# A change to a kernel

A Trainium2 kernel in raw Bass. Each change is traced through the code before it is run; then its result is given, and at the end why.

## The inputs

From the reference program:

~~~python
kernel_name = 'mk_gnn_preln_d4_gnn_r8_c3aec7'
~~~

The reference program's inputs, by name, type and shape:

~~~text
x: float32 [1250, 512]
src: int32 [20000]
dst: int32 [20000]
edge_type_2: int32 [20000]
node_vec1: float32 [1250, 1]
L0_gnn_f_w1: float32 [64, 16]
L0_gnn_f_b1: float32 [16]
L0_gnn_f_w2: float32 [16, 16]
L0_gnn_f_b2: float32 [16]
L0_gnn_s1_w: float32 [4, 16, 512]
L0_gnn_s1_b: float32 [4, 512]
L0_gnn_b1_w: float32 [4, 16, 512]
L0_gnn_b1_b: float32 [4, 512]
L0_gnn_wq: float32 [4, 512, 512]
L0_gnn_bq: float32 [4, 512]
L0_gnn_wk: float32 [4, 512, 512]
L0_gnn_bk: float32 [4, 512]
L0_gnn_wv: float32 [4, 512, 512]
L0_gnn_bv: float32 [4, 512]
L0_gnn_wo: float32 [4, 512, 512]
L0_gnn_bo: float32 [4, 512]
L0_gnn_s2_w: float32 [4, 16, 512]
L0_gnn_s2_b: float32 [4, 512]
L0_gnn_b2_w: float32 [4, 16, 512]
L0_gnn_b2_b: float32 [4, 512]
L0_gnn_m_w1: float32 [4, 512, 512]
L0_gnn_m_b1: float32 [4, 512]
L0_gnn_m_w2: float32 [4, 512, 512]
L0_gnn_m_b2: float32 [4, 512]
L1_gnn_wc: float32 [512, 512]
L1_gnn_wn: float32 [512, 512]
L1_gnn_bias: float32 [512]
L2_gnn_basis1: float32 [30, 512, 512]
L2_gnn_att1: float32 [2, 30]
L2_gnn_gate_w1: float32 [2, 512, 1]
L2_gnn_root1: float32 [512, 512]
L2_gnn_bias1: float32 [512]
L2_gnn_basis2: float32 [30, 512, 512]
L2_gnn_att2: float32 [2, 30]
L2_gnn_gate_w2: float32 [2, 512, 1]
L2_gnn_root2: float32 [512, 512]
L2_gnn_bias2: float32 [512]
L3_gnn_label: int32 [1]
L3_gnn_W1_l: float32 [512, 512]
L3_gnn_W1_r: float32 [512, 512]
L3_gnn_b1: float32 [512]
L3_gnn_W2_l: float32 [512, 512]
L3_gnn_W2_r: float32 [512, 512]
L3_gnn_b2: float32 [512]
~~~

## The kernel

This version passes the check below. Parts that the changes do not touch are left out, as marked.

~~~python
from contextlib import ExitStack
import numpy as np
import concourse.bass as bass
from concourse import mybir
F32, F32R, F16, BF16 = mybir.dt.float32, mybir.dt.float32r, mybir.dt.float16, mybir.dt.bfloat16
I32 = mybir.dt.int32
ALU, ACT, AX = mybir.AluOpType, mybir.ActivationFunctionType, mybir.AxisListType
N, D, E = 1250, 512, 20000
P = 125
T = N // P
KD = D // 128
HEADS, BLOCKS, BASES = 4, 4, 30
DH = D // HEADS
COND, FREQS = 16, 32
EC = E // P
BUCKETS = 2 * T
RUNS = 4
PLACE = T * N + 12
GROUP, STEPS = 512, 4
GROUPS = (E + BUCKETS * (GROUP - 1)) // GROUP
SLOTS = GROUPS * STEPS
QUARTER = 314
HALF = 2 * QUARTER
# ... lines 24 to 28 left out
PREP = (10, 20, 30)
# ... lines 30 to 36 left out
        self.slot, self.full, self.reuse, self.emptied = slot, full, reuse, emptied
# ... lines 38 to 47 left out
    def project(h, part=None):
# ... lines 49 to 105 left out
        self.n, self.slot, self.kind, self.h, self.j, self.before = n, n % 2, kind, h, j, before
# ... lines 107 to 123 left out
def build(nc, a, out):
    stack = ExitStack()
    with stack:
        def sem(name):
            return stack.enter_context(nc.semaphore(name))
        def sb_in(ctx):
            return lambda name, shape, dt: ctx.enter_context(nc.sbuf_tensor(name, shape, dt))
# ... lines 131 to 133 left out
        ct2_d = nc.dram_tensor("ct2_d", (N, N), F16, kind="Internal").ap()
        crow_d = nc.dram_tensor("crow_d", (N, N), F16, kind="Internal").ap()
        x = sb("x", [P, T, D], F32)
        yT = sb("yT", [128, KD, N], F32)
        big = sb("big", [128, T * D], F32)
        vrow = big[0:P, :].rearrange("p (t d) -> p t d", d=D)
        hidT = big[:, 0:KD * N].rearrange("p (k n) -> p k n", n=N)
        w = [sb(f"w{s}", [128, KD, D], F32) for s in range(3)]
        ident = sb("ident", [128, 128], F32)
        brow = sb("brow", [P, 3, D], F32)
# ... lines 144 to 150 left out
        zcol = sb("zcol", [128, 1], F32)
# ... lines 152 to 156 left out
        ps = stack.enter_context(nc.psum_tensor("ps", [128, 8 * 512], F32))
# ... lines 158 to 161 left out
        def lin_ps(job, parts, n, c0=0):
            return ps[0:parts, 3072 + 512 * job.slot + c0:3072 + 512 * job.slot + c0 + n]
        def post_ps(job, parts, n, c0=0):
# ... lines 165 to 168 left out
        o_ps = ps[:, 2048:3072]
        o_halves = in_banks(128, 2048)
        def scale_ps(t):
            return ps[0:P, (t % 2) * 1024:(t % 2) * 1024 + D]
        def turn_ps(t):
            return ps[:, (t % 2) * 1024 + 512:(t % 2) * 1024 + 1024].rearrange("p (k n) -> p k n", k=KD)
        lin_full = sem("lin_full")
        lin_empty = [sem(f"lin_empty{s}") for s in range(2)]
# ... lines 177 to 189 left out
        bucket_placed = sem("bucket_placed")
        places_zeroed = sem("places_zeroed")
        ct2_out = [sem(f"ct2_out{t}") for t in range(T // 2)]
        ct_ready = sem("ct_ready")
# ... lines 194 to 200 stand in the diff
        silu_ready = sem("silu_ready")
        zexp_ready = sem("zexp_ready")
        var_ready = sem("var_ready")
# ... lines 204 to 209 left out
        x0_ready = sem("x0_ready")
        scale_full = sem("scale_full")
        stage_in = sem("stage_in")
        cw_ready = sem("cw_ready")
# ... lines 214 to 217 left out
        blk_done = sem("blk_done")
# ... lines 219 to 221 left out
        score_full = sem("score_full")
# ... lines 223 to 227 left out
        psum_done = sem("psum_done")
        o_copied = sem("o_copied")
        xbias_done = sem("xbias_done")
# ... lines 231 to 238 stand in the diff
        def per_node_rows(dt, half):
# ... lines 240 to 245 stand in the diff
        fb2 = sk("fb2", [128, 1], F32)
        freq = sk("freq", [2 * FREQS, 1], F32)
        quarter = sk("quarter", [2 * FREQS, 1], F32)
        noise = yT[0:2 * FREQS, 0, :]
        turns = yT[0:2 * FREQS, 1, :]
        whole = yT[0:2 * FREQS, 2, :]
        emb = yT[0:2 * FREQS, 3, :]
# ... lines 253 to 255 left out
        adj = ExitStack()
        sa = sb_in(adj)
        onehot_src = sa("onehot_src", [128, 4, N], F16)
# ... lines 259 to 268 stand in the diff
        key = sa("key", [P, EC], F32)
        bucket_iota = sa("bucket_iota", [P, BUCKETS], F32)
        oh = sa("oh", [P, BUCKETS, EC], F32)[:]
        incl = big[0:P, 0:BUCKETS * EC].rearrange("p (b c) -> p b c", c=EC)
# ... lines 273 to 276 left out
        cnt = sa("cnt", [P, BUCKETS], F32)
        tri = sa("tri", [P, P], F32)
        ones_sq = sa("ones_sq", [P, 128], F32)
        toti = sa("toti", [128, BUCKETS], I32)
        ngr = sa("ngr", [128, BUCKETS], F32)
        egr = sa("egr", [128, BUCKETS], F32)
        base = sa("base", [P, BUCKETS], F32)
        base2 = sa("base2", [P, BUCKETS], F32)
        pos = sa("pos", [P, EC], F32)
        posi = sa("posi", [P, EC], I32)
        ia = sa("ia", [P, EC], I32)
        ib = sa("ib", [P, EC], I32)
# ... lines 289 to 301 stand in the diff
        skip_x = sm("skip_x", [P, T - 1, D], F32)[:]
        sm("qk_hi_end", [P, 5000 - (T - 1) * D], F32)
        lite_ring = sm("lite_ring", [128, 4, D], F32)
# ... lines 305 to 309 left out
        qk_hi = sl("qk_hi", [128, 2, 2, N], F32R)
        qk_lo = sl("qk_lo", [128, 2, 2, N], F32R)
        prob = sl("prob", [P, 3, HALF], F32)
        pacc = sl("pacc", [P, N], F32)
        oT = sl("oT", [128, N], F32)
# ... lines 315 to 321 stand in the diff
        bcol = sl("bcol", [128, 3, KD], F32)
        mxp = sl("mxp", [P, T, 2], F32)
        nmx = sl("nmx", [P, T], F32R)
        mx = sl("mx", [P, T], F32)
        ident_r = sl("ident_r", [P, P + 1], F32R)
        rden = sl("rden", [P, T], F32)
        ones_r = sl("ones_r", [128, 128], F32R)
# ... lines 329 to 332 left out
        so("ct_place", [P, PLACE], F16)
        py = so("py", [P, 2, D], F32)
        pieces = so("pieces", [P, 2, T, D], F32R)
        counts_r = so("counts_r", [P, 2, T, P], F32R)
        ct2 = so("ct2", [P, T, N], F16)
# ... lines 338 to 342 left out
        mixed = [[big[:, r * KD * D:(r + 1) * KD * D].rearrange("p (k n) -> p k n", n=D) for r in range(2)],
                 [w[0], w[1]]]
        gate_row = [big[0:P, 2 * KD * D:2 * KD * D + 2 * D].rearrange("p (r d) -> p r d", d=D), brow[:, 0:2, :]]
# ... lines 346 to 354 left out
        mixed_out = sem("mixed_out")
# ... lines 356 to 383 left out
        def _(sp):
# ... lines 385 to 392 left out
            for layer in range(2):
                for r in range(2):
                    sp.dma_start(gate_rows_d[layer, r, :].rearrange("(k p) -> k p", p=128),
                                 a["gate_w"].rearrange("p (a k r) -> a r k p", a=2, r=2)[layer, r, :, :],
# ... lines 397 to 409 stand in the diff
            sp.dma_start(stage, a["cw1"][0]).then_inc(stage_in, 16)
            def load_block(i):
                sp.dma_start(brow[:], a["brow"][i].partition_broadcast(P)).then_inc(blkc_in, 16)
                sp.dma_start(bcol[:].rearrange("p k c -> p (k c)"), a["bcol"][i]).then_inc(blkc_in, 16)
# ... lines 414 to 419 stand in the diff
                    sp.dma_start(w[s][:], a[name][j].rearrange("(k p) n -> p k n", p=128)).then_inc(w_in[s], 16)
                sp.wait_ge(lin_full, g["v"][-1].full)
                load(0, "wo", i)
                sp.wait_ge(lin_full, g["proj"][HEADS - 1][-1].full)
# ... lines 424 to 438 left out
                sp.wait_ge(lin_full, g["out"][HEADS - 1][-1].full)
                if i + 1 < BLOCKS:
                    load(0, "wv", i + 1)
                sp.wait_ge(cw_ready, at(i, 2, 2))
                sp.dma_start(stage, a["cw1"][i + 1]).then_inc(stage_in, 16)
                if i + 1 < BLOCKS:
                    basis_chunks(4, EARLY)
                    sp.wait_ge(lin_full, g["up"][-1].full)
                    load(1, "wq", i + 1)
                    sp.wait_ge(lin_full, g["down"][0].full)
# ... lines 449 to 451 left out
                    sp.wait_ge(lin_full, g["down"][-1].full)
                    load(2, "wk", i + 1)
                else:
                    sp.wait_ge(cw_ready, 2 * BLOCKS + 1)
# ... lines 456 to 460 left out
                    sp.dma_start(brow[:], a["post_rows"][0:3, :].partition_broadcast(P)).then_inc(post_in, 16)
                    basis_chunks(EARLY, BASES)
                sp.wait_ge(lite_mixed, i + 1)
                sp.dma_start(mixed_d[:, i * 128:(i + 1) * 128, :].rearrange("r p n -> p r n"), lite_acc).then_inc(mixed_out, 16)
            g = plan_post()
            sp.wait_ge(blk_done, 2)
            sp.dma_start(w[2][:], a["wk"][BLOCKS].rearrange("(k p) n -> p k n", p=128)).then_inc(root_in, 16)
            sp.dma_start(att_w[:].rearrange("p r b -> p (r b)"), a["att"][2 * BASES:].partition_broadcast(128)).then_inc(att_in, 16)
            sp.wait_ge(mixed_out, 16 * BLOCKS)
# ... lines 470 to 479 left out
            sp.dma_start(brow[:, 2, :], a["post_rows"][4, :].partition_broadcast(P)).then_inc(rows3_in, 16)
            sp.wait_ge(gate_read, 2 * T)
            sp.dma_start(brow[:, 0, :], a["post_rows"][3, :].partition_broadcast(P)).then_inc(rows3_in, 16)
# ... lines 483 to 487 left out
        def _(pool):
# ... lines 489 to 499 left out
            nc.gpsimd.memset(zcol[:], 0.0)
            nc.gpsimd.iota(gi[:], pattern=[[1, GROUPS + 1]], base=0, channel_multiplier=0,
                           allow_small_or_imprecise_dtypes=True)
            nc.gpsimd.iota(col_iota[:], pattern=[[1, N]], base=1, channel_multiplier=0,
                           allow_small_or_imprecise_dtypes=True)
            for half in range(2):
                rows = slice(half * FREQS, (half + 1) * FREQS)
                nc.gpsimd.drain()
                nc.gpsimd.iota(freq[rows, :], pattern=[[0, 1]], base=1, channel_multiplier=1,
                               allow_small_or_imprecise_dtypes=True)
                nc.gpsimd.memset(quarter[rows, :], 0.25 * half)
# ... lines 511 to 513 left out
            nc.gpsimd.affine_select(out=ident[:], in_=ident[:], compare_op=ALU.not_equal, fill=1.0, base=0,
                                    pattern=[[-1, 128]], channel_multiplier=1)
            nc.gpsimd.affine_select(out=ident16[:], in_=ident16[:], compare_op=ALU.not_equal, fill=1.0, base=0,
# ... lines 517 to 519 left out
            for c in range(EC):
                if c >= 4:
                    pool.wait_ge(edge_placed, c - 3)
# ... lines 523 to 528 stand in the diff
                if g:
                    pool.wait_ge(bucket_placed, g)
                else:
                    pool.wait_ge(places_zeroed, 1)
                nc.gpsimd.tensor_copy(typed[:, bass.ds(place, N // 2)],
                                      run[:, g % RUNS, :].bitcast(I32)).then_inc(bucket_placed, 1)
# ... lines 535 to 550 stand in the diff
                    nc.gpsimd.tensor_tensor(rstd[:, t:t + 1], var[:, t:t + 1], mhalf[:, t:t + 1], ALU.pow).then_inc(tile_rstd, 1)
            for i in range(BLOCKS):
                for half in range(2):
                    tile_powers(2 * i + half)
                    if half == 0:
                        stack_matrices(1, at(i, 32, 32))
                        nc.gpsimd.drain().then_inc(cw_ready, 1)
                    pool.wait_ge(xn_ready, at(i, 2 * T, T * (half + 1)))
                    pool.wait_ge(blkc_in, at(i, 32, 32))
                    nc.gpsimd.tensor_tensor(x[:], x[:], brow[:, 1 + half:2 + half, :].to_broadcast([P, T, D]),
# ... lines 561 to 566 left out
                    if half:
                        stack_matrices(0, at(i, 32, 48))
                        nc.gpsimd.drain().then_inc(cw_ready, 1)
                        continue
                    for h in range(HEADS):
                        for j in range(2 * T):
# ... lines 573 to 579 left out
                            if j % T == 0:
                                nc.gpsimd.tensor_tensor(pacc[:, c0:c0 + nn], prob[:, n % 3, p0:p0 + nn],
                                                        zcol[0:P, :].to_broadcast([P, nn]), ALU.add).then_inc(psum_done, 1)
# ... lines 583 to 591 left out
            def late_load(dst_, src_, job, signal):
                pool.wait_ge(post_full, job.full)
# ... lines 594 to 599 left out
            pool.wait_ge(mixed_out, 16 * BLOCKS)
            pool.wait_ge(blk_done, 2)
            nc.gpsimd.dma_start(ct2[:], count_rows(ct2_d)).then_inc(ct2_in, 16)
# ... lines 603 to 605 left out
            pool.wait_ge(post_full, g["mean1"][-1].full)
# ... lines 607 to 623 left out
        def _(dve):
# ... lines 625 to 661 left out
            dve.wait_ge(lin_full, jt.full)
            V.tensor_scalar(toti[:], lin_ps(jt, 128, BUCKETS), float(GROUP - 1), None,
                            ALU.add).then_inc(lin_empty[jt.slot], 1)
            V.tensor_copy(base[:], lin_ps(jb, P, BUCKETS)).then_inc(lin_empty[jb.slot], 1)
# ... lines 666 to 717 left out
            def first_norm():
# ... lines 719 to 727 left out
                V.tensor_tensor(turns, turns, whole, ALU.subtract)
# ... lines 729 to 740 left out
            def cond_low(n):
                (c0, nn), job = COLS[n], cj[n]
                dve.wait_ge(cond_hi, n + 1)
                V.scalar_tensor_tensor(out=condS[64:128, c0:c0 + nn],
                                       in0=ps[64:128, 3072 + 512 * job.slot:3072 + 512 * job.slot + nn],
                                       scalar=fb2[64:128, :], in1=condS[64:128, c0:c0 + nn].bitcast(F32),
# ... lines 747 to 753 stand in the diff
                V.tensor_tensor(onehot_dst[:, g % 2, :, :], col_iota[:, 0:P].unsqueeze(1).to_broadcast([128, STEPS, P]),
                                es[:, 1, g * STEPS:(g + 1) * STEPS].unsqueeze(2).to_broadcast([128, STEPS, P]), ALU.is_equal)
                for j in range(STEPS):
# ... lines 757 to 759 left out
                    V.tensor_scalar(onehot_src[:, n % 4, :], col_iota[:], es[:, 0, n:n + 1], None, ALU.is_equal).then_inc(onehot_ready, 1)
                if g == PREP[0]:
                    first_norm()
                if g == PREP[2]:
# ... lines 764 to 785 stand in the diff
                V.drain()
                V.bn_aggr(mv[:, t, :], stats[:, t % 2, :])
                V.drain()
# ... lines 789 to 801 left out
            def norm_tiles(k, update, beside=None):
                for t in range(T + 2):
# ... lines 804 to 810 left out
                    if t < T and beside is not None:
                        beside(t)
# ... lines 813 to 822 stand in the diff
                                               in1=qk_hi[:, h % 2, which, c0:c0 + nn].bitcast(F32),
                                               op0=ALU.add, op1=ALU.subtract).then_inc(lin_empty[job.slot], 1)
                def masked_max(h, j):
                    s = SCORES["max", h, j]
                    t, c0 = j // 2, HALVES[j % 2]
                    dve.wait_ge(score_full, at(i, SCORES_PER_BLOCK, s.n + 1))
                    V.tensor_tensor_reduce(out=score_ps(s.slot), in0=score_ps(s.slot), in1=in_quarters(mneg[:, t, c0:c0 + HALF]),
                                           scale=1.0, scalar=-BIG, op0=ALU.add, op1=ALU.max,
                                           accum_out=mxp[:, t, j % 2:j % 2 + 1]).then_inc(max_done, 1)
                def negate_max(h):
                    V.drain()
                    V.tensor_tensor(mx[:], mxp[:, :, 0], mxp[:, :, 1], ALU.max)
# ... lines 835 to 843 stand in the diff
                    V.tensor_scalar(per_in[:], per_in[:], 1.0, None, ALU.max)
# ... lines 845 to 859 stand in the diff
                    V.scalar_tensor_tensor(out=x[:, t, :], in0=lin_ps(job, P, D), scalar=rden[:, t:t + 1],
                                           in1=x[:, t, :], op0=ALU.mult, op1=ALU.add).then_inc(lin_empty[job.slot], 1)
                for h in range(HEADS):
                    if h == 1:
                        dve.wait_ge(xbias_done, at(i, 2, 1))
                    for j in range(2 * T):
                        n = h * 2 * T + j
                        t, c0, nn = j % T, HALVES[j // T], HALF
                        if h + 1 < HEADS:
                            masked_max(h + 1, j)
                        dve.wait_ge(exp_done, at(i, EXPS, n + 1))
                        V.scalar_tensor_tensor(out=prob[:, n % 3, 0:nn], in0=prob[:, n % 3, 0:nn], scalar=BIG,
# ... lines 872 to 874 left out
                    if h + 1 < HEADS:
                        negate_max(h + 1)
                    if h + 2 < HEADS:
                        low_parts(h + 2, 0)
                        low_parts(h + 2, 1)
                    job = g["den"][h]
                    dve.wait_ge(lin_full, job.full)
                    V.tensor_scalar(rden[:], lin_ps(job, P, T), 1.0e-30, None, ALU.max).then_inc(lin_empty[job.slot], 1)
# ... lines 883 to 906 left out
                def add_down(t):
                    job = g["down"][t]
                    dve.wait_ge(lin_full, job.full)
                    V.tensor_tensor(x[:, t, :], x[:, t, :], lin_ps(job, P, D), ALU.add).then_inc(lin_empty[job.slot], 1)
# ... lines 911 to 915 left out
                else:
# ... lines 917 to 921 left out
                    V.drain().then_inc(blk_done, 1)
# ... lines 923 to 944 left out
            def split_rows(jobs, scale, extra):
                for t, job in enumerate(jobs):
                    split[0] += 1
                    dve.wait_ge(first_piece, split[0])
                    if scale is None:
                        V.tensor_tensor(pieces[:, 1, t, :], post_ps(job, P, D), pieces[:, 0, t, :].bitcast(F32),
                                        ALU.subtract).then_inc(post_empty[job.slot], 1)
                    else:
                        V.scalar_tensor_tensor(out=pieces[:, 1, t, :], in0=post_ps(job, P, D), scalar=scale(t),
                                               in1=pieces[:, 0, t, :].bitcast(F32), op0=ALU.mult,
                                               op1=ALU.subtract).then_inc(post_empty[job.slot], 1)
                    V.drain().then_inc(pieces_ready, 1)
                    mix(extra)
            def add_to(rows, t, job, scale=None):
                dve.wait_ge(post_full, job.full)
# ... lines 960 to 995 left out
            for r in range(2):
                split_rows(g["msg", 0, r], lambda t: gate[:, t, r:r + 1], 1)
                for t, job in enumerate(g["agg", 0, r]):
                    if r == 0:
                        dve.wait_ge(post_full, job.full)
                        V.tensor_tensor(agg[:, t, :], post_ps(job, P, D), brow[:, 1, :], ALU.add).then_inc(post_empty[job.slot], 1)
# ... lines 1002 to 1021 left out
            for t in range(T):
                job = g["mean3", 0][t]
                dve.wait_ge(post_full, job.full)
                V.scalar_tensor_tensor(out=agg[:, t, :], in0=post_ps(job, P, D), scalar=per_in[:, t:t + 1],
                                       in1=brow[:, 0, :], op0=ALU.mult, op1=ALU.add).then_inc(post_empty[job.slot], 1)
# ... lines 1027 to 1040 left out
        def _(act):
# ... lines 1042 to 1047 left out
            A.activation(typed[:].bitcast(F32), zcol[0:P, :].to_broadcast([P, PLACE]), ACT.Copy).then_inc(places_zeroed, 1)
            for g in range(GROUPS):
                act.wait_ge(*((group_full, g) if g else (onehot_used, STEPS)))
                if g >= RUNS:
                    act.wait_ge(bucket_placed, g - RUNS + 1)
                A.activation(run[:, g % RUNS, :], ps[0:P, (g % 2) * 1536:(g % 2) * 1536 + N], ACT.Copy).then_inc(run_ready, 1)
                if g + 1 < GROUPS:
                    A.activation(carry[:, (g + 1) % 2, :], ident16[:], ACT.Copy, scale=same[0:P, g:g + 1]).then_inc(carry_ready, 1)
                if g == PREP[0]:
                    act.wait_ge(norm_ready, 1)
                    for t in range(T):
                        A.activation(x[:, t, :], x[:, t, :], ACT.Relu, bias=nmr[:, t:t + 1], scale=rstd[:, t:t + 1]).then_inc(x0_ready, 1)
# ... lines 1060 to 1062 left out
                if g == PREP[1]:
                    for (c0, nn), job in zip(COLS, hj):
                        act.wait_ge(lin_full, job.full)
                        A.activation(z[:, c0:c0 + nn], lin_ps(job, COND, nn), ACT.Identity, bias=fb1[:]).then_inc(lin_empty[job.slot], 1)
                    A.drain()
                    A.activation(zexp, z, ACT.Exp, scale=-1.0).then_inc(zexp_ready, 1)
                if g in COND_AT:
# ... lines 1070 to 1085 stand in the diff
                        act.wait_ge(tile_norm, k * T + t + 1)
                        if t >= 2:
                            act.wait_ge(scaled_ready, k * T + t - 1)
                        A.activation(xn[:, t % 2, :], x[:, t, :], ACT.Identity, bias=nmr[:, t:t + 1],
                                     scale=rstd[:, t:t + 1]).then_inc(xn_ready, 1)
                    if t:
                        act.wait_ge(turn_full, k * T + t)
                        A.activation(yT[:, :, (t - 1) * P:t * P], turn_ps(t - 1)[:, :, 0:P], ACT.Copy).then_inc(turned_ready, 1)
            norm(0)
            for i in range(BLOCKS):
                g = plan_block(walk)
                act.wait_ge(blkc_in, at(i, 32, 32))
                def high_parts(h, part=None):
                    for n in PARTS[part]:
                        job = g["proj"][h][n]
                        which, (c0, nn) = n // 3, COLS[n % 3]
                        act.wait_ge(lin_full, job.full)
                        A.activation(qk_hi[:, h % 2, which, c0:c0 + nn], lin_ps(job, 128, nn), ACT.Identity,
                                     bias=bcol[:, which, h:h + 1]).then_inc(hi_ready, 1)
                def max_row(h):
                    for n, job in enumerate(g["mrow"][h]):
                        t0, t1 = 4 * n, min(4 * n + 4, T)
                        act.wait_ge(lin_full, job.full)
                        A.activation(mrow[0:1, t0 * P:t1 * P].rearrange("o (t n) -> o t n", n=P),
                                     lin_ps(job, 1, (t1 - t0) * (P + 1)).rearrange("o (t n) -> o t n", n=P + 1)[:, :, 0:P],
                                     ACT.Copy).then_inc(lin_empty[job.slot], 1)
                def copy_o(h, half):
                    act.wait_ge(pv_done, at(i, EXPS, h * 2 * T + (half + 1) * T))
                    if h == 0 and half == 0:
                        act.wait_ge(cw_ready, at(i, 2, 2))
                    if h and half == 0:
                        act.wait_ge(lin_full, g["out"][h - 1][-1].full)
# ... lines 1118 to 1126 stand in the diff
                high_parts(1, 0)
# ... lines 1128 to 1133 stand in the diff
                        act.wait_ge(score_full, at(i, SCORES_PER_BLOCK, s.n + 1))
                        if n >= 3:
                            act.wait_ge(pv_done, at(i, EXPS, n - 2))
                            act.wait_ge(psum_done, at(i, EXPS, n - 2))
                        A.activation(in_quarters(prob[:, n % 3, :]), score_ps(s.slot), ACT.Exp, scale=DH ** -0.5).then_inc(exp_done, 1)
# ... lines 1139 to 1151 left out
                for n, job in enumerate(g["up"]):
                    k, (c0, nn) = n % KD, COLS[n // KD]
                    act.wait_ge(lin_full, job.full)
                    A.activation(hidT[:, k, c0:c0 + nn], lin_ps(job, 128, nn), ACT.Relu,
                                 bias=bcol[:, 2, k:k + 1]).then_inc(lin_empty[job.slot], 1)
# ... lines 1157 to 1175 left out
            def convert_counts(counts, gathers, t):
                n = len(converted)
                if n >= 2:
                    act.wait_ge(post_full, converted[n - 2].full)
                A.activation(counts_r[:, n % 2, :, :], counts[:, :, t * P:(t + 1) * P], ACT.Copy).then_inc(counts_ready, 1)
                converted.append(gathers[t])
            def high_parts_and_counts(jobs, counts, gathers, scale=None, rows=None):
                for t in range(2):
                    convert_counts(counts, gathers, t)
                for t, job in enumerate(jobs):
                    act.wait_ge(post_full, job.full)
                    A.activation(pieces[:, 0, t, :], post_ps(job, P, D), ACT.Copy,
                                 scale=1.0 if scale is None else scale(t)).then_inc(first_piece, 1)
# ... lines 1189 to 1215 left out
            high_parts_and_counts(g["msg", 0, 1], ct2, g["agg", 0, 1], lambda t: gate[:, t, 1:2],
                                  rows=(TURN2, agg, ACT.Relu, agg_ready, 0, hidT))
            gate_power(1)
            high_parts_and_counts(g["msg", 1, 0], ct, g["agg", 1, 0], lambda t: gate[:, t, 0:1])
            high_parts_and_counts(g["msg", 1, 1], ct2, g["agg", 1, 1], lambda t: gate[:, t, 1:2],
                                  rows=(NORM3, x, ACT.Relu, *normed(NORM3), yT))
# ... lines 1222 to 1225 left out
        def _(pe):
            mm = nc.tensor.matmul
            walk = Walk()
            def reuse(job):
                if job.reuse is not None:
                    pe.wait_ge(lin_empty[job.slot], job.reuse)
# ... lines 1232 to 1234 left out
            mm(lin_ps(jb, P, BUCKETS), tri[:], cnt[:], start=True, stop=True).then_inc(lin_full, 1)
            mm(lin_ps(jt, 128, BUCKETS), ones_sq[:], cnt[:], start=True, stop=True).then_inc(lin_full, 1)
# ... lines 1237 to 1243 left out
            for g in range(GROUPS):
                if g >= 2:
                    pe.wait_ge(run_ready, g - 1)
                for j in range(STEPS):
                    n = g * STEPS + j
                    pe.wait_ge(onehot_ready, n + 1)
                    for c0, nn in WIDE:
                        last = mm(ps[0:P, (g % 2) * 1536 + c0:(g % 2) * 1536 + c0 + nn], onehot_dst[:, g % 2, j, :],
                                  onehot_src[:, n % 4, c0:c0 + nn], start=(j == 0), stop=(g == 0 and j == STEPS - 1))
                    last.then_inc(onehot_used, 1)
                if g:
                    pe.wait_ge(carry_ready, g)
                    pe.wait_ge(run_ready, g)
                    for c0, nn in WIDE:
                        last = mm(ps[0:P, (g % 2) * 1536 + c0:(g % 2) * 1536 + c0 + nn], carry[:, g % 2, :],
                                  run[:, (g - 1) % RUNS, c0:c0 + nn], start=False, stop=True)
                    last.then_inc(group_full, 1)
                if g == PREP[1]:
                    pe.wait_ge(pre_in, 80)
                    pe.wait_ge(emb_ready, 2)
                    for (c0, nn), job in zip(COLS, hj):
                        reuse(job)
                        mm(lin_ps(job, COND, nn), fw1[:], emb[:, c0:c0 + nn], start=True, stop=True).then_inc(lin_full, 1)
                if g in COND_AT:
                    pe.wait_ge(silu_ready, 1)
                    (c0, nn), job = COLS[COND_AT.index(g)], cj[COND_AT.index(g)]
# ... lines 1270 to 1286 stand in the diff
                    last = mm(lin_ps(job, P, D), lhs[:, k, t * P:(t + 1) * P], weight[:, k, :],
                              start=(k == 0), stop=(k == KD - 1))
                last.then_inc(lin_full, 1)
            def col_product(job, lhs, chunk, weight, m):
                c0, nn = COLS[chunk]
                reuse(job)
                for k in range(KD):
                    last = mm(lin_ps(job, 128, nn), weight[:, k, m * 128:(m + 1) * 128], lhs[:, k, c0:c0 + nn],
                              start=(k == 0), stop=(k == KD - 1))
                last.then_inc(lin_full, 1)
            def norm_scale(k, t):
                ln = k % 2
                mm(scale_ps(t), condS[:, t * P:(t + 1) * P], cw[:, 2 * ln, :], start=True, stop=True).then_inc(scale_full, 1)
            def norm_turn(k, t):
                ln, n = k % 2, k * T + t
# ... lines 1302 to 1304 left out
                for c in range(KD):
                    o = turn_ps(t)[:, c, 0:P + 1]
                    mm(o, cw[:, 2 * ln + 1, c * 128:(c + 1) * 128], condS[:, t * P:(t + 1) * P + 1],
                       start=True, stop=False)
                    last = mm(o[:, 0:P], y[:, t % 2, c * 128:(c + 1) * 128], ident[0:P, 0:P], start=False, stop=True)
                last.then_inc(turn_full, 1)
            def norm_tiles(k, update, product):
                for t in range(T + 3):
                    if t < T:
                        update(t)
                    if t == 0:
                        pe.wait_ge(cw_ready, k + 1)
# ... lines 1317 to 1343 left out
            for i in range(BLOCKS):
# ... lines 1345 to 1350 left out
                def projected(h):
                    for job in g["proj"][h][-2:]:
                        pe.wait_ge(lin_empty[job.slot], job.emptied)
# ... lines 1354 to 1369 left out
                def exp_scores(h, j):
# ... lines 1371 to 1373 left out
                    rows = slice(t * P, (t + 1) * P)
# ... lines 1375 to 1384 left out
                def weighted_values(h, j):
# ... lines 1386 to 1389 left out
                    for b in range(2):
                        last = mm(o_halves[:, b, :], vrow[:, t, h * DH:(h + 1) * DH],
                                  prob[:, n % 3, b * QUARTER:(b + 1) * QUARTER],
                                  start=(t == 0), stop=(t == T - 1))
                    last.then_inc(pv_done, 1)
                def max_row(h):
                    pe.wait_ge(neg_max_ready, at(i, HEADS, h + 1))
                    for n, job in enumerate(g["mrow"][h]):
                        reuse(job)
                        tiles = range(4 * n, min(4 * n + 4, T))
                        for t in tiles:
                            last = mm(lin_ps(job, 1, P + 1, (t - 4 * n) * (P + 1)), nmx[:, t:t + 1], ident_r[:],
                                      start=True, stop=True)
                        last.then_inc(lin_full, 1)
                def row_written(h):
                    for job in g["mrow"][h][-2:]:
                        pe.wait_ge(lin_empty[job.slot], job.emptied)
# ... lines 1407 to 1415 stand in the diff
                project(1, 1)
                max_row(0)
                project(1, 2)
                for job in g["v"][-2:]:
                    pe.wait_ge(lin_empty[job.slot], job.emptied)
                def attended(h, t):
                    job = g["out"][h][t]
                    reuse(job)
                    mm(lin_ps(job, P, D), oT[:, t * P:(t + 1) * P], w[0][:, h, :], start=True, stop=True).then_inc(lin_full, 1)
                for h in range(HEADS):
# ... lines 1426 to 1452 left out
                    last.then_inc(lin_full, 1)
# ... lines 1454 to 1463 left out
                for job in g["up"][-2:]:
                    pe.wait_ge(lin_empty[job.slot], job.emptied)
# ... lines 1466 to 1477 left out
            def post_reuse(job):
                if job.reuse is not None:
                    pe.wait_ge(post_empty[job.slot], job.reuse)
                elif job.slot >= 3:
                    for before in blocks[-1]["down"][-2:]:
                        pe.wait_ge(lin_empty[before.slot], before.emptied)
# ... lines 1484 to 1593 left out
~~~

## The check

Each version is built for the chip and then run in the instruction-level simulator with its race detector on. The run must end, and the outputs must be finite and agree with the reference within bounds. A version can fail by a data race, a semaphore race, a deadlock, NaN or inf, wrong values, a read of memory that it has not written, or a refusal by the build. The simulator fills memory that was never written with NaN and refuses most reads of bytes that still belong to an earlier tile.

## Change 1, to the kernel above

~~~diff
--- before.py
+++ after.py
@@ -194,7 +194,7 @@
         crow_ps_full = sem("crow_ps_full")
         crow_copied = sem("crow_copied")
         mneg_ready = sem("mneg_ready")
-        crow_out = [sem(f"crow_out{s}") for s in range(2)]
+        crow_out = [sem(f"crow_out{s}") for s in range(3)]
         pre_in = sem("pre_in")
         phase_ready = sem("phase_ready")
         emb_ready = sem("emb_ready")
@@ -231,8 +231,7 @@
         out_done = sem("out_done")
         sums_read = sem("sums_read")
         def turned_counts(s):
-            home, n = (yT.rearrange("p k n -> p (k n)"), s) if s < 2 else (big, s - 2)
-            return home[0:P, :].bitcast(F16)[:, n * N:(n + 1) * N]
+            return prob[:].rearrange("p s n -> p (s n)").bitcast(F16)[:, (s % 3) * N:(s % 3 + 1) * N]
         keep = ExitStack()
         sk = sb_in(keep)
         typed = sk("typed", [P, PLACE], I32)
@@ -240,6 +239,7 @@
             return typed[:, half * (PLACE // 2):(half + 1) * (PLACE // 2)].bitcast(dt)[:, 0:T * N].rearrange("p (t n) -> p t n", n=N)
         ct, typed1, mneg = per_node_rows(F16, 0), per_node_rows(F16, 1), per_node_rows(BF16, 1)
         condS = sk("condS", [128, N + 2], F32R)
+        ident16 = sk("ident16", [P, P], F16)
         fw1 = sk("fw1", [2 * FREQS, COND], F32)
         fw2 = sk("fw2", [COND, 128], F32)
         fb1 = sk("fb1", [COND, 1], F32)
@@ -259,10 +259,16 @@
         onehot_dst = sa("onehot_dst", [128, 2, STEPS, P], F16)
         col_iota = sa("col_iota", [128, N], F16)
         run = sa("run", [P, RUNS, N], F16)
+        carry = sa("carry", [P, 2, P], F16)
+        es = sa("es", [128, 2, SLOTS], F32)
+        gi = sa("gi", [128, GROUPS + 1], F32)
+        gcmp = sa("gcmp", [128, GROUPS + 1, BUCKETS], F32)
+        bk = sa("bk", [128, GROUPS + 1], F32)
+        same = sa("same", [128, GROUPS], F32)
+        placef = sa("placef", [128, GROUPS], F32)
+        placei = sa("placei", [128, GROUPS], I32)
         row_hot = sa("row_hot", [P, 4, 128], F16)
         slot_hot = sa("slot_hot", [P, 4, 2, SLOTS], F16)
-        carry = sa("carry", [P, 2, P], F16)
-        ident16 = sa("ident16", [P, P], F16)
         esrc = sa("esrc", [P, EC], I32)
         edst = sa("edst", [P, EC], I32)
         etyp = sa("etyp", [P, EC], I32)
@@ -289,13 +295,6 @@
         ic = sa("ic", [P, EC], I32)
         slot_row = sa("slot_row", [P, EC], F32)
         slot_col = sa("slot_col", [P, EC], F32)
-        gi = sa("gi", [128, GROUPS + 1], F32)
-        gcmp = sa("gcmp", [128, GROUPS + 1, BUCKETS], F32)
-        bk = sa("bk", [128, GROUPS + 1], F32)
-        same = sa("same", [128, GROUPS], F32)
-        placef = sa("placef", [128, GROUPS], F32)
-        placei = sa("placei", [128, GROUPS], I32)
-        es = sa("es", [128, 2, SLOTS], F32)
         adj.close()
         mlp = ExitStack()
         sm = sb_in(mlp)
@@ -315,7 +314,7 @@
         xn = pacc[:, 0:2 * D].rearrange("p (s d) -> p s d", d=D)
         y = prob[:].rearrange("p s n -> p (s n)")[:, 0:2 * D].rearrange("p (s d) -> p s d", d=D)
         skip_x_last = prob[:].rearrange("p s n -> p (s n)")[:, 2 * D:3 * D]
-        junk = prob[:].rearrange("p s n -> p (s n)").bitcast(F16)[:, 0:N]
+        junk = pacc[:].bitcast(F16)[:, 0:N]
         cw = sl("cw", [128, 4, D], F32R)
         stage = oT[:, 0:2 * D].rearrange("p (a d) -> p a d", d=D)
         mrow = sl("mrow", [128, N], F32R)
@@ -397,13 +396,6 @@
                                  allow_slow_non_contiguous=True).then_inc(gate_rows_out, 16)
             sp.wait_ge(payload_ready, 1)
             sp.dma_start(noise, a["node_vec1"].partition_broadcast(2 * FREQS)).then_inc(phase_ready, 16)
-            sp.wait_ge(bucket_placed, GROUPS)
-            for t in range(0, T, 2):
-                sp.dma_start(ct2_d[t * P:(t + 2) * P, :].rearrange("(t p) n -> p t n", p=P),
-                             typed1[:, t:t + 2, :]).then_inc(ct2_out[t // 2], 16)
-            for s in range(T):
-                sp.wait_ge(crow_copied, s + 1)
-                sp.dma_start(crow_d[s * P:(s + 1) * P, :], turned_counts(s)).then_inc(crow_out[0 if s < 2 else 1], 16)
             walk = Walk()
             walk.n = 8
             sp.wait_ge(blk_done, 1)
@@ -414,6 +406,13 @@
                 sp.wait_ge(cw_ready, at(i, 2, 1))
                 sp.dma_start(stage, a["cw2"][i]).then_inc(stage_in, 16)
             load_block(0)
+            sp.wait_ge(bucket_placed, GROUPS)
+            for t in range(0, T, 2):
+                sp.dma_start(ct2_d[t * P:(t + 2) * P, :].rearrange("(t p) n -> p t n", p=P),
+                             typed1[:, t:t + 2, :]).then_inc(ct2_out[t // 2], 16)
+            for s in range(T):
+                sp.wait_ge(crow_copied, s + 1)
+                sp.dma_start(crow_d[s * P:(s + 1) * P, :], turned_counts(s)).then_inc(crow_out[s % 3], 16)
             for i in range(BLOCKS):
                 g = plan_block(walk)
                 def load(s, name, j):
@@ -523,6 +522,14 @@
                 nc.gpsimd.tensor_scalar(row_hot[:, c % 4, :], col_iota[0:P, 0:128], slot_row[:, c:c + 1], None,
                                         ALU.is_equal).then_inc(row_hot_ready, 1)
             nc.gpsimd.drain()
+            def stack_matrices(ln, loads):
+                pool.wait_ge(stage_in, loads)
+                mine = cw[:, 2 * ln:2 * ln + 2, :]
+                nc.gpsimd.tensor_tensor(mine, stage, zcol[:].unsqueeze(1).to_broadcast([128, 2, D]), ALU.add)
+                nc.gpsimd.drain()
+                for rows in (slice(32, 64), slice(96, 128)):
+                    nc.gpsimd.tensor_tensor(mine[rows], stage[rows], mine[rows].bitcast(F32), ALU.subtract)
+                    nc.gpsimd.drain()
             for g in range(GROUPS):
                 pool.wait_ge(run_ready, g + 1)
                 place = pool.value_load(placei[0:1, g:g + 1], min_val=0, max_val=(PLACE + (T - 1) * N) // 2)
@@ -535,16 +542,9 @@
                 if g == PREP[0] - 2:
                     pool.wait_ge(var_ready, 1)
                     nc.gpsimd.tensor_tensor(rstd[:], var[:], mhalf[:], ALU.pow).then_inc(rstd_ready, 1)
-            def stack_matrices(ln, loads):
-                pool.wait_ge(stage_in, loads)
-                mine = cw[:, 2 * ln:2 * ln + 2, :]
-                nc.gpsimd.tensor_tensor(mine, stage, zcol[:].unsqueeze(1).to_broadcast([128, 2, D]), ALU.add)
-                nc.gpsimd.drain()
-                for rows in (slice(32, 64), slice(96, 128)):
-                    nc.gpsimd.tensor_tensor(mine[rows], stage[rows], mine[rows].bitcast(F32), ALU.subtract)
-                    nc.gpsimd.drain()
-            stack_matrices(0, 16)
-            nc.gpsimd.drain().then_inc(cw_ready, 1)
+                if g == PREP[1]:
+                    stack_matrices(0, 16)
+                    nc.gpsimd.drain().then_inc(cw_ready, 1)
             def tile_powers(k):
                 for t in range(T):
                     pool.wait_ge(tile_var, k * T + t + 1)
@@ -747,7 +747,13 @@
                                        op0=ALU.add, op1=ALU.subtract).then_inc(lin_empty[job.slot], 1)
             dve.wait_ge(edge_placed, EC)
             V.tensor_copy(es[:].rearrange("p a s -> p (a s)"), o_ps[:, 0:2 * SLOTS])
-            V.drain()
+            V.memset(ones_r[:].bitcast(F32), 1.0)
+            V.memset(mrow[:].bitcast(F32), 0.0)
+            V.memset(condS[:, N:N + 2].bitcast(F32), 0.0)
+            V.memset(ident_r[:].bitcast(F32), 0.0)
+            V.drain()
+            V.tensor_copy(ident_r[:, 0:P], ident[0:P, 0:P])
+            V.drain().then_inc(blk_done, 1)
             for g in range(GROUPS):
                 if g >= 2:
                     dve.wait_ge(onehot_used, STEPS * (g - 1))
@@ -764,22 +770,16 @@
                     finish_silu()
                 if g - 2 in COND_AT:
                     cond_low(COND_AT.index(g - 2))
-            dve.wait_ge(bucket_placed, GROUPS)
-            for t in range(T):
+            dve.wait_ge(x0_ready, T)
+            def add_counts(t):
+                if t == 0:
+                    dve.wait_ge(bucket_placed, GROUPS)
                 V.tensor_tensor(ct[:, t, :], ct[:, t, :], typed1[:, t, :], ALU.add).then_inc(ct_ready, 1)
-            for s in range(T):
+            def mask_row(s):
                 dve.wait_ge(crow_copied, s + 1)
                 if s % 2 == 0:
                     dve.wait_ge(ct2_out[s // 2], 16)
                 V.tensor_scalar(mneg[:, s, :], turned_counts(s), 0.0, -BIG, ALU.is_equal, ALU.mult).then_inc(mneg_ready, 1)
-            dve.wait_ge(x0_ready, T)
-            V.memset(ones_r[:].bitcast(F32), 1.0)
-            V.memset(mrow[:].bitcast(F32), 0.0)
-            V.memset(condS[:, N:N + 2].bitcast(F32), 0.0)
-            V.memset(ident_r[:].bitcast(F32), 0.0)
-            V.drain()
-            V.tensor_copy(ident_r[:, 0:P], ident[0:P, 0:P])
-            V.drain().then_inc(blk_done, 1)
             def tile_statistics(t):
                 V.drain()
                 V.bn_stats(stats[:, t % 2, :], x[:, t, :])
@@ -813,10 +813,12 @@
             norm_tiles(0, lambda t: None)
             for i in range(BLOCKS):
                 g = plan_block(walk)
-                def low_parts(h, part=None):
+                def low_parts(h, part=None, beside=None):
                     for n in PARTS[part]:
                         job = g["proj"][h][n]
                         which, (c0, nn) = n // 3, COLS[n % 3]
+                        if beside is not None and n:
+                            beside(n - 1)
                         dve.wait_ge(hi_ready, at(i, 6 * HEADS, 6 * h + n + 1))
                         V.scalar_tensor_tensor(out=qk_lo[:, h % 2, which, c0:c0 + nn], in0=lin_ps(job, 128, nn),
                                                scalar=bcol[:, which, h:h + 1],
@@ -835,9 +837,22 @@
                     V.drain()
                     V.tensor_scalar(nmx[:], mx[:], -1.0, None, ALU.mult)
                     V.drain().then_inc(neg_max_ready, 1)
-                low_parts(0)
+                def two_counts(n):
+                    add_counts(2 * n)
+                    add_counts(2 * n + 1)
+                low_parts(0, None, None if i else two_counts)
                 dve.wait_ge(blkc_in, at(i, 32, 32))
-                dve.wait_ge(crow_out[1], 16 * (T - 2))
+                for t, job in enumerate(g["v"]):
+                    dve.wait_ge(lin_full, job.full)
+                    V.tensor_tensor(vrow[:, t, :], lin_ps(job, P, D), brow[:, 0, :], ALU.add).then_inc(lin_empty[job.slot], 1)
+                    if i == 0:
+                        mask_row(t)
+                    masked_max(0, 2 * t)
+                    masked_max(0, 2 * t + 1)
+                negate_max(0)
+                if i:
+                    dve.wait_ge(mixed_out, 16 * i)
+                low_parts(1)
                 if i == 0:
                     dve.wait_ge(edges_counted, 2)
                     V.tensor_tensor(per_out, per_out, edges_out[:, :, 1], ALU.add)
@@ -845,15 +860,6 @@
                     V.drain()
                     V.reciprocal(per_out, per_out)
                     V.reciprocal(per_in[:], per_in[:])
-                for t, job in enumerate(g["v"]):
-                    dve.wait_ge(lin_full, job.full)
-                    V.tensor_tensor(vrow[:, t, :], lin_ps(job, P, D), brow[:, 0, :], ALU.add).then_inc(lin_empty[job.slot], 1)
-                    masked_max(0, 2 * t)
-                    masked_max(0, 2 * t + 1)
-                negate_max(0)
-                if i:
-                    dve.wait_ge(mixed_out, 16 * i)
-                low_parts(1)
                 def add_out(h, t):
                     job = g["out"][h][t]
                     dve.wait_ge(lin_full, job.full)
@@ -1070,16 +1076,17 @@
                     (c0, nn), job = COLS[COND_AT.index(g)], cj[COND_AT.index(g)]
                     act.wait_ge(lin_full, job.full)
                     A.activation(condS[:, c0:c0 + nn], lin_ps(job, 128, nn), ACT.Identity, bias=fb2[:]).then_inc(cond_hi, 1)
-            for s in range(T):
+            def copy_turned(s):
                 act.wait_ge(crow_ps_full, s + 1)
-                src_ps = ps[0:P, (s % 2) * 1024:(s % 2) * 1024 + 1024].bitcast(F16)
+                if s >= 3:
+                    act.wait_ge(crow_out[s % 3], 16 * (s // 3))
+                    act.wait_ge(mneg_ready, s - 2)
+                src_ps = o_ps[0:P, :].bitcast(F16)
                 for t0, nt in ((0, 8), (8, T - 8)):
                     last = A.activation(turned_counts(s)[:, t0 * P:(t0 + nt) * P].rearrange("p (t n) -> p t n", n=P),
                                         src_ps[:, t0 * 128:t0 * 128 + nt * (P + 1)].rearrange("p (t n) -> p t n", n=P + 1)[:, :, 0:P],
                                         ACT.Copy, accum_out=edges_out[:, s, t0 // 8:t0 // 8 + 1])
                 last.then_inc(crow_copied, 1)
-            act.wait_ge(crow_out[0], 32)
-            act.wait_ge(mneg_ready, 2)
             def norm(k):
                 for t in range(T + 1):
                     if t < T:
@@ -1118,9 +1125,12 @@
                     if half:
                         act.wait_ge(o_copied, at(i, 2 * HEADS, 2 * h + 1))
                     A.activation(in_quarters(oT[:, HALVES[half]:HALVES[half] + HALF]), o_halves, ACT.Copy).then_inc(o_copied, 1)
+                if i == 0:
+                    act.wait_ge(bucket_placed, GROUPS)
                 high_parts(0)
                 if i == 0:
                     for t in range(T):
+                        copy_turned(t)
                         A.activation(junk, ct[:, t, :], ACT.Copy, accum_out=per_in[:, t:t + 1])
                         A.drain()
                     A.drain().then_inc(edges_counted, 2)
@@ -1128,6 +1138,10 @@
                 high_parts(1, 1)
                 max_row(0)
                 high_parts(1, 2)
+                if i == 0:
+                    for b in range(3):
+                        act.wait_ge(crow_out[b], 16 * len(range(b, T, 3)))
+                    act.wait_ge(mneg_ready, T)
                 for h in range(HEADS):
                     for j in range(2 * T):
                         s, n = SCORES["exp", h, j], h * 2 * T + j
@@ -1270,17 +1284,16 @@
                     reuse(job)
                     mm(lin_ps(job, 128, nn), fw2[:], silu[:, c0:c0 + nn], start=True, stop=True).then_inc(lin_full, 1)
             pe.wait_ge(run_ready, GROUPS)
-            for s in range(T):
-                if s >= 2:
-                    pe.wait_ge(crow_copied, s - 1)
-                dst_ps = ps[0:P, (s % 2) * 1024:(s % 2) * 1024 + 1024].bitcast(F16)
+            def turn_counts(s):
+                if s:
+                    pe.wait_ge(crow_copied, s)
+                dst_ps = o_ps[0:P, :].bitcast(F16)
                 for t in range(T):
                     if s == 0:
                         pe.wait_ge(ct_ready, t + 1)
                     c0 = t * (P + 1) if t < 8 else 1024 + (t - 8) * (P + 1)
                     last = nc.tensor.transpose(dst_ps[:, c0:c0 + P], ct[:, t, s * P:(s + 1) * P], ident16[:])
                 last.then_inc(crow_ps_full, 1)
-            pe.wait_ge(crow_copied, T)
             def row_product(job, lhs, t, weight):
                 reuse(job)
                 for k in range(KD):
@@ -1407,9 +1420,13 @@
                 project(0, 3)
                 pe.wait_ge(w_in[0], at(i, 32, 16))
                 for t, job in enumerate(g["v"]):
+                    if i == 0 and t == 0:
+                        turn_counts(0)
                     row_product(job, yT, t, w[0])
                     if t == 0:
                         projected(0)
+                    if i == 0 and t + 1 < T:
+                        turn_counts(t + 1)
                     max_scores(0, 2 * t)
                     max_scores(0, 2 * t + 1)
                 project(1, 0)
~~~

### Trace

1. The diff in order.
- `crow_out` grows to three semaphores. `turned_counts(s)` moves from `yT`/`big` to `prob`, slot s % 3.
- `ident16` moves to the kept stack; `carry`, `es`, `gi`, `gcmp`, `bk`, `same`, `placef`, `placei` move up in the `sa` stack. `junk` moves from `prob` to `pacc`.
- SP: the `ct2_d` and `crow_d` stores move behind `load_block(0)`.
- Pool: `stack_matrices` moves up; the first call sits at g == 20.
- DVE: the constant memsets and the first `blk_done` come before the group loop. `add_counts` runs beside `low_parts(0)`, `mask_row` inside the v loop, and the degree work after `low_parts(1)`.
- ACT: `copy_turned` runs beside the `junk` sums and reads `o_ps`; new waits come after `high_parts(1, 2)`.
- PE: `turn_counts` runs inside the v loop and writes `o_ps`.

2. Do three turned rows fit in `prob`? It has 3*628*4 = 7536 bytes per partition; three rows take 3*1250*2 = 7500. They fit. In `pacc`, `junk` takes 2500 of 5000 bytes.

3. Are `sa` buffers overwritten while the groups run? GROUPS = 30220 // 512 = 59, SLOTS = 236. Printed sizes give `onehot_src` 0-10000, `onehot_dst` to 12000, `col_iota` to 14500, `run` to 24500, `carry` to 25000, `es` to 26888 and `placei` to about 32900. If `sl` starts at the same base, `qk_hi` is 0-20000, `qk_lo` to 40000, `prob` to 47536, `pacc` to 52536, `oT` to 57536, `cw` to 65728, then `mrow`. The early writes (`stage` in `oT`, `cw`, `mrow`, `ident_r`, `ones_r`) lie above the live group buffers. The edge buffers underneath are spent once `dve.wait_ge(edge_placed, EC)` passes. Omitted allocations could shift these numbers, but the regrouping puts the long-lived names low.

4. Can `qk_hi` or `qk_lo` hit `run`? ACT runs `act.wait_ge(bucket_placed, GROUPS)` before `high_parts(0)`. DVE's first `qk_lo` write waits for `hi_ready`, so it inherits that. Pool's reads of `run` and `placei` are finished. Closed by that ACT wait.

5. Early `blk_done`. SP may now load `brow`, `bcol` and `stage` before `first_norm`. Whether `first_norm` or the code around it reads `brow` lies in left-out lines. For `cw`: `stage_in` reaches 16 after `blk_done` 1, Pool stacks at g == 20, SP waits `cw_ready` 1, then loads `cw2`. No cycle appears.

6. `add_counts`: `beside(n - 1)` for n = 1..5 gives `two_counts(0..4)`, tiles 0 to 9. `ct_ready` reaches 10. PE's `turn_counts(0)` waits for 1 to 10, after `project(0, 3)`. The DVE wait for `bucket_placed` needs only Pool, which needs only the groups. No deadlock.

7. Slot reuse of `turned_counts`.
- s = 0..2: no wait. The earlier user `y` was read by norm turns, and `crow_ps_full` comes later on PE.
- s = 3: `crow_out[0]` at 16 and `mneg_ready` at 1; row 0 is stored and masked.
- s = 9: `crow_out[0]` at 48 covers rows 0, 3, 6; `mneg_ready` at 7 covers row 6.
- The final ACT waits are 16*4, 16*3, 16*3 and `mneg_ready` 10, so exponentials write `prob` only after all readers. Each increment goes to a slot whose previous store has been awaited by the copy that feeds it, so no mixing of completions.

8. PSUM. `o_ps` is banks 4 and 5. `turn_counts(s)` writes them after `crow_copied` s. F16 columns reach 1008 and then 1024 + 252, so each transpose stays in one bank. The first `pv` matmul follows `exp_done`, and ACT's drains stand between the last `copy_turned` and the exponentials. Lin slots use banks 6 and 7. The removed `crow_copied` T wait is thus covered.

9. The v loop across engines, t = 0: PE does turn 0, v0, turn 1 (waits `crow_copied` 1, which ACT gives after `high_parts(0)`), then scores 0 and 1. DVE adds v0, waits `crow_copied` 1 and `ct2_out[0]`, masks row 0. ACT's copy 3 needs only mask 0. At t = 9, DVE waits `crow_copied` 10, from turn 9 issued during t = 8. SP's stores block only loads that follow v. The loop moves forward.

10. Who orders the new mask row against its reader? `mask_row(t)` ends with
`V.tensor_scalar(mneg[:, s, :], turned_counts(s), ...).then_inc(mneg_ready, 1)`.
The next call, `masked_max(0, 2 * t)`, does
`dve.wait_ge(score_full, at(i, SCORES_PER_BLOCK, s.n + 1))`
and then reads `in1=in_quarters(mneg[:, t, c0:c0 + HALF])`. Trip t = 0: DVE writes `mneg[:, 0, 0:1250]`, and its next datapath instruction reads `mneg[:, 0, 0:628]`. There is no `V.drain()` between them and no DVE wait on `mneg_ready`.

11. Does `score_full` carry the order indirectly? It comes from PE's max score products. Nothing printed on PE waits for `mneg_ready`; its only printed waiters are ACT's `copy_turned(s)` for s >= 3 and ACT's wait after `high_parts(1, 2)`. The turn for row t + 1 depends on `crow_copied` t + 1, which precedes the mask. Copy t + 3 waits for mask t, but comes after the scores of t in PE's order. So no path leads from mask t to score 2t; the same holds at t = 5 and t = 9.

12. Does VectorE's own queue close it? The Trainium skill's VectorE page says that the pipeline flush is no visibility fence: a read of what the preceding DVE instruction wrote, with no semaphore, was measured stale at the tail. The code itself puts `V.drain()` between such pairs, as in `negate_max` and `tile_statistics`. Before the change the masks were written ahead of the drain giving `blk_done`; that drain has moved ahead of the group loop and no longer stands between them. The suspicion stands.

13. Remaining places. The degree work after `low_parts(1)` waits `edges_counted` 2, and its drain before `V.reciprocal` stays. `junk` in `pacc` is followed by an ACT drain before Pool's sums. No further fault is seen.

14. Weighing: the slot counts, capacity and cross-engine cycle all hold. The unfenced write of `mneg[:, t, :]` followed by its read on VectorE is present in all ten trips and depends on no schedule. The forecast is a report from the race detector at the first `masked_max` of block 0.

Verdict before the run: it fails with a data race (chance of passing: 10 in 100).

### Result

The version failed with a data race.

~~~text
RaceCondition: Single-core race (core 0)
READ(typed) without proper synchronization with prior op WRITE(typed) which is DVE instruction #757, but this READ is only synchronized with DVE instructions through #755.
Prior Instruction I-4626 : DVE TensorScalarPtr wait:S[ct2_out0]>=16 out=[dt.bfloat16@typed_set+12512:[[25024, 125], [1, 1250]]] in=[dt.float16@prob_set:[[3768, 125], [1, 1250]], 0, -1000000000000000000000000000000] op0=AluOpType.is_equal reverse0=False op1=AluOpType.mult reverse1=False apply_transpose=False is_tensor_scalar_addr=False is_scalar_tensor_tensor=False is_tensor_tensor_scan=False negate_second_output=False  update:S[mneg_ready]++1
Current Instruction I-4628 : DVE TENSOR_TENSOR_REDUCE_ADD_MAX wait:S[score_full]>=1 out=[dt.float32@ps_set:[[4096, 125], [512, 2], [1, 314]], dt.float32@mxp_set:[[20, 125], [1, 1]]] in=[dt.float32@ps_set:[[4096, 125], [512, 2], [1, 314]], dt.bfloat16@typed_set+12512:[[25024, 125], [1, 628]], -1000000000000000000000000000000, 1] isa_opcode=174 verify=True op_name=TENSOR_TENSOR_REDUCE_ADD_MAX rd1_en=True subdim=0 shape=CustomDveShape.TTSS imm2=0.0 row=1 perf_max=0 stateful=False 
~~~

## Trying a fix

Steps 10 to 12 found this: the prior WRITE, #757, is `mask_row(0)` on `mneg`; the READ, I-4628, is `masked_max(0, 0)`, which is synchronized only through #755. A `V.drain()` after each `mask_row(t)` supplies the order in all ten trips and keeps the interleaving.

~~~diff
--- before.py
+++ after.py
@@ -848,4 +848,5 @@
                     if i == 0:
                         mask_row(t)
+                        V.drain()
                     masked_max(0, 2 * t)
                     masked_max(0, 2 * t + 1)
~~~

The drain stands between the mask's write and both `masked_max` reads of row t, as in `negate_max`. It waits only for earlier VectorE work, so it adds no cross-engine cycle, and no semaphore count changes. The remaining risk is a fault that this race hid: later reuse of `prob` or `pacc`, or the moved degree work beside left-out lines. The counts recounted for those places hold, so a pass is likely. Chance of passing: 85 in 100.

The patched version passed the check.

The run confirms the repair in the simulator; the patched version was not run on a chip. The drain cures the fault. It sits inside `if i == 0:`, so blocks 1 to 3 are untouched, and the interleaving of masks and scores is kept. The printed code shows no second place to mend.

## Why change 1 failed

The rule that decides the case is the race detector's, as its message shows: VectorE's queue order alone does not count as synchronization between a write and a later read. Before the change the mask loop stood ahead of `V.drain().then_inc(blk_done, 1)`, which protected these lines.

Harm on a chip is unclear. The Trainium skill says that a same-engine read after write is unsafe without a semaphore, and for a tile's tail measured staleness in about the last 32 bf16 columns, with none after one intervening DVE op. The first read stops at column 628 of 1250, and the second has the first between; but in a 2-port perf mode, which 16-bit SBUF operands of even length allow, the write is split at column 625, so the columns just below 625 are also written last.

The trace in hindsight. Steps 10 to 12 decided it. Two side claims are false. Step 6, Pool "needs only the groups": Pool also waits for `var_ready` 1 and, at g = 20, `stage_in` 16. Step 9, "copy 3 needs only mask 0": it also waits for `crow_ps_full` 4 and `crow_out[0]` 16. Step 12 did not test the skill's measured tail against the 628 columns read. Steps 3 and 11 rested partly on left-out allocations and PE lines; the result supports step 11. Step 5 left the early `brow` load open; the patched version leaves that load as it is and passes, which settles it for the simulator.

To carry over. When a change takes away the drain between a VectorE write and a later VectorE read of the same bytes, look for another drain, or a semaphore wait that really depends on the write; a wait on another engine's semaphore does not count by itself.
